# A change to a kernel

A Trainium2 kernel in raw Bass for eight cores. Each change is traced through the code before it is run; then its result is given, and at the end why.

## The inputs

From the reference program:

~~~python
kernel_name = 'mk_seq_postln_d1_jaxref_4096_dffe32'
def setup_inputs(seed: int = 0):
    np.random.seed(seed)
    _w = jnp.asarray
    def _L0_attn_setup():
        import jax, jax.numpy as jnp
        import numpy as np
        EMB_DIM = 4096
        N_HEADS = 32
        QKV_DIM = EMB_DIM // N_HEADS
        B, S = (4, 4096)
        key = jax.random.key(seed)
        ks = jax.random.split(key, 7)
        std = 1.0 / np.sqrt(EMB_DIM)
        x = jax.random.normal(ks[0], (B, S, EMB_DIM), dtype=jnp.float32)
        Wq = jax.random.normal(ks[1], (EMB_DIM, QKV_DIM, N_HEADS), dtype=jnp.float32) * std
        bq = jnp.zeros((QKV_DIM, N_HEADS), dtype=jnp.float32)
        Wk = jax.random.normal(ks[2], (EMB_DIM, QKV_DIM, 1), dtype=jnp.float32) * std
        bk = jnp.zeros((QKV_DIM, 1), dtype=jnp.float32)
        Wv = jax.random.normal(ks[3], (EMB_DIM, QKV_DIM, 1), dtype=jnp.float32) * std
        bv = jnp.zeros((QKV_DIM, 1), dtype=jnp.float32)
        return {'x': x, 'Wq': Wq, 'bq': bq, 'Wk': Wk, 'bk': bk, 'Wv': Wv, 'bv': bv}
    _L0_attn_in = _L0_attn_setup()
    def _L0_ffn_setup():
        import jax, jax.numpy as jnp
        import numpy as np
        SCALING = 32.0 / 16.0
        key = jax.random.key(seed)
        ks = jax.random.split(key, 7)
        B, T, D, O, R, E = (4, 2048, 4096, 4096, 16, 8)
        x = jax.random.normal(ks[0], (B, T, D), dtype=jnp.float32)
        base_W = jax.random.normal(ks[1], (O, D), dtype=jnp.float32) * D ** (-0.5)
        base_b = jax.random.normal(ks[2], (O,), dtype=jnp.float32) * 0.01
        router_W = jax.random.normal(ks[3], (2 * E - 1, D), dtype=jnp.float32) * D ** (-0.5)
        router_b = jax.random.normal(ks[4], (2 * E - 1,), dtype=jnp.float32) * 0.01
        A = jax.random.normal(ks[5], (E, R, D), dtype=jnp.float32) * D ** (-0.5)
        Bm = jax.random.normal(ks[6], (E, O, R), dtype=jnp.float32) * R ** (-0.5)
        assigned_idx = 0
        others = [i for i in range(E) if i != assigned_idx]
        expert_map = jnp.array([assigned_idx] * E + others, dtype=jnp.int32)
        return {'x': x, 'base_W': base_W, 'base_b': base_b, 'router_W': router_W, 'router_b': router_b, 'A': A, 'B': Bm, 'expert_map': expert_map}
    _L0_ffn_in = _L0_ffn_setup()
    _d = {
        "L0_attn_x": _L0_attn_in["x"],
        "L0_attn_Wq": _L0_attn_in["Wq"],
        "L0_attn_bq": _L0_attn_in["bq"],
        "L0_attn_Wk": _L0_attn_in["Wk"],
        "L0_attn_bk": _L0_attn_in["bk"],
        "L0_attn_Wv": _L0_attn_in["Wv"],
        "L0_attn_bv": _L0_attn_in["bv"],
        "L0_ffn_base_W": _L0_ffn_in["base_W"],
        "L0_ffn_base_b": _L0_ffn_in["base_b"],
        "L0_ffn_router_W": _L0_ffn_in["router_W"],
        "L0_ffn_router_b": _L0_ffn_in["router_b"],
        "L0_ffn_A": _L0_ffn_in["A"],
        "L0_ffn_B": _L0_ffn_in["B"],
        "L0_ffn_expert_map": _L0_ffn_in["expert_map"],
    }
    _x0 = _d["L0_attn_x"]
    _d["L0_attn_x"] = jax.random.normal(jax.random.fold_in(jax.random.key(seed), 1), (2, 8192, 4096), dtype=_x0.dtype)
    del _x0
    return _d
~~~

## The kernel

This version passes the check below. Parts that the changes do not touch are left out, as marked.

~~~python
from contextlib import ExitStack
import numpy as np
import ml_dtypes
import concourse.bass as bass
import concourse.mybir as mybir
from concourse.bass_utils import run_bass_kernel_spmd
F32 = mybir.dt.float32
BF16 = mybir.dt.bfloat16
I32 = mybir.dt.int32
AF = mybir.ActivationFunctionType
ALU = mybir.AluOpType
AX = mybir.AxisListType
NT = 2048
T = 16
NCH = 32
D = 4096
NHS = 16
HW = 256
SCALE_Q = 1.0 / float(np.sqrt(128.0))
EPS = 1e-5
NQP = 64
AHEAD = 7
SUMMED = 11
NSTEP = 8 * T
ZCOLS = 13 * HW
NJ = 6
def bf(a):
    return np.ascontiguousarray(a).astype(ml_dtypes.bfloat16)
class Sem:
    def __init__(self, nc, st, name):
        self.h = st.enter_context(nc.semaphore(name))
        self.n = 0
    def inc(self, instr, amount=1):
        instr.then_inc(self.h, amount)
        self.n += amount
        return self.n
class Ring:
    def __init__(self, nc, st, name, r):
        self.s = [Sem(nc, st, f"{name}{i}") for i in range(r)]
        self.r = r
        self.i = 0
    def issue(self, eng, out, in_):
        self.s[self.i % self.r].inc(eng.dma_start(out, in_), 16)
        self.i += 1
    def landed(self, eng, i):
        eng.wait_ge(self.s[i % self.r].h, 16 * (i // self.r + 1))
def ahead_order():
    order = [(0, 0), (0, 1), (1, 0), (1, 1)]
    for t in range(2, 12):
        order += [(0, t), (1, t)]
    order += [(0, t) for t in range(12, 16)]
    order += [(1, t) for t in range(12, 16)]
    for h in range(2, AHEAD):
        order += [(h, t) for t in range(T)]
    return order
def gemm_mms(n):
    return 18 + n % 2
def beside_order():
    per = sum(gemm_mms(n) for n in range(NSTEP)) / NSTEP
    total = sum(gemm_mms(n) for n in range(NSTEP)) // NCH
    left = {h: list(range(T)) for h in range(AHEAD, 12)}
    order = []
    h = AHEAD
    for j in range(total):
# ... lines 65 to 74 left out
BESIDE, REST = beside_order()
JOBS = [("z", h, t, False) for h, t in ahead_order()]
NA = len(JOBS)
JOBS += [("z", h, t, o) for h, t, o in BESIDE]
NB = len(JOBS)
AFTER = [("z", 11, t, True) for t in REST[:4]]
# ... lines 81 to 88 left out
NJOB = len(JOBS)
RAW = {(h, t): not o for kind, h, t, o in JOBS if kind == "z"}
FIRST, FINAL = {}, {}
RAWEND = {}
STORE = {}
BY_ACT, BY_DVE, BY_AR = {}, {}, {}
for _k, (_kind, _h, _t, _o) in enumerate(JOBS):
# ... lines 96 to 98 left out
        STORE[_k] = len(STORE)
# ... lines 100 to 103 left out
    elif _kind == "d":
        BY_DVE[_k] = len(BY_DVE)
    else:
        BY_AR[_k] = len(BY_AR)
NSTORE = len(STORE)
SLOT = {h: h % 2 for h in range(14)}
SLOT[14], SLOT[15] = 2, 0
TURN = {}
for _h in range(NHS):
    TURN[_h] = sum(1 for g in range(_h) if SLOT[g] == SLOT[_h])
START = np.concatenate([[0], np.cumsum([gemm_mms(n) for n in range(NSTEP)])]).tolist()
def done_step(k):
    e = (k - NA + 1) * NCH
    return next(n for n in range(NSTEP) if START[n + 1] >= e)
W_BEFORE = {4: 10, 5: 24, 6: 38, 7: 52}
W_TILE = {h: (done_step(FINAL[h - 2]) + 2) // 8 + 1 for h in (9, 10, 11, 12)}
assert max(W_TILE.values()) < T, W_TILE
SUM_AT = {9: W_TILE[9] + 1, 10: W_TILE[10] + 1}
def row_home(t):
    return t if t < 6 else t - 6
SLOTS_U = (4, 10, 16, 22, 28)
SLOTS_V = (8, 20)
def build_program():
    nc = bass.Bass("TRN2", target_bir_lowering=False, dynamic_dma_scratch_size=4096)
    def dram(name, shape, dt=F32, kind="ExternalInput"):
        return nc.dram_tensor(name, shape, dt, kind=kind).ap()
# ... lines 130 to 132 left out
    wv_d = dram("wv", [128, NCH, 128])
# ... lines 134 to 144 left out
    z_d = dram("z", [NT, ZCOLS], BF16, "Internal")
    p = np.arange(128)
    eye = np.eye(128, dtype=np.float32)
# ... lines 148 to 156 left out
    iota_h = nc.inline_tensor(bf(np.tile(io.reshape(1, 120), (128, 1))), "c_iota")
    st = ExitStack()
    with st:
        st.enter_context(nc.allow_low_precision(reason="sums in float32, rounded once as stored"))
        mk = lambda name: Sem(nc, st, name)
        base0 = ((nc.sbuf_base + 31) // 32) * 32
        top = nc.sbuf_usable_end
        mem = {}
        def place(at, *what):
            for name, n, dt in what:
                sz = n * (2 if dt is BF16 else 4)
                mem[name] = nc.alloc_sbuf_tensor_at(name, [128, n], dt, offset=at)
                at += (sz + 31) // 32 * 32
            assert at <= top, (what[-1][0], at, top)
            return at
        at = place(base0, ("xT", T * D, BF16))
        wat = at
        at = place(at, ("w0", NCH * HW, BF16), ("w1", NCH * HW, BF16))
        at = place(at, ("wr", SUMMED * HW, BF16), ("std", T, F32), ("ep2", T, F32),
                   ("bn2", T * 54, F32), ("mv2", 2 * T, F32), ("ln2", T, F32), ("rs2", T, F32), ("nmn", T, F32),
                   ("nm2", T, F32))
        regQ = at
        at = place(regQ, ("qk", T * 256, BF16))
        place(regQ, *[(f"wqs{i}", 2048, BF16) for i in range(4)])
        regT = at
        at = place(regT + 8192, ("wqk", NCH * 258, BF16), ("wv", NCH * 128, BF16),
                   ("biasqk", 256, F32))
        regV = at
        at = place(regV, ("vT", NT, BF16), *[(f"zo{i}", HW, BF16) for i in range(4)])
        b1 = place(regT, ("qe0", 2048, BF16), ("qe1", 2048, BF16), ("p0", 2048, BF16),
                   ("p1", 2048, BF16), ("dmask", 2048, BF16),
                   ("vm0", 512, BF16), ("vm1", 512, BF16),
                   *[(f"km{i}{x}", 128, BF16) for i in range(2) for x in range(2)],
                   ("qm0", 128, BF16), ("qm1", 128, BF16))
        b1 = place(b1, ("nm", 128, BF16), ("nmsw", 128, BF16), ("tq0", 128, BF16),
                   ("tq1", 128, BF16), ("t1q", 128, F32), ("e0", 128, F32), ("e1", 128, F32),
                   ("ou0", 128, F32), ("ou1", 128, F32), ("rc", 64, F32), ("kmx", 1, F32),
                   ("kmn", 1, F32), ("onef", 128, F32), ("oneb", 128, BF16), ("sxb", 128, F32),
                   ("sq", 2048, BF16))
        assert b1 <= regV, (b1, regV)
        place(at, ("sr0", 512, BF16), ("sr1", 512, BF16), ("idm", 128, BF16), ("idf", 128, F32),
              ("sel", 6, F32), ("sxn", T, F32), ("var1", T, F32), ("lnv", T, F32),
              ("rst", T, F32), ("epsc", 1, F32), ("bvc", 1, F32), ("bqc", 1, F32),
# ... lines 200 to 219 left out
        rows = [nc.alloc_sbuf_tensor_at(f"row{t}", [128, D], BF16,
                                        offset=base0 + row_home(t) * D * 2).ap() for t in range(T)]
        y8 = [nc.alloc_sbuf_tensor_at(f"y8_{q}", [128, 512], F32,
                                      offset=base0 + 10 * D * 2 + q * 2048).ap() for q in range(8)]
        pS = [st.enter_context(nc.psum_tensor(f"pS{i}", [128, 1024], F32)).ap() for i in range(2)]
        pN = st.enter_context(nc.psum_tensor("pN", [128, 512], F32)).ap()
        pM = st.enter_context(nc.psum_tensor("pM", [128, 512], F32)).ap()
        pF = [st.enter_context(nc.psum_tensor(f"pF{i}", [128, 512], F32)).ap() for i in range(2)]
# ... lines 228 to 230 left out
        W = [m[f"w{i}"].rearrange("p (c n) -> p c n", c=NCH) for i in range(3)]
        wqk = m["wqk"].rearrange("p (c n) -> p c n", c=NCH)
        wv = m["wv"].rearrange("p (c n) -> p c n", c=NCH)
# ... lines 234 to 236 left out
        vT, WRt, idm, idf = m["vT"], m["wr"], m["idm"], m["idf"]
        QE = [m["qe0"], m["qe1"]]
        PB = [m["p0"], m["p1"]]
        KM = [[m["km00"], m["km01"]], [m["km10"], m["km11"]]]
        QM = [m["qm0"], m["qm1"]]
        low_, high_ = m["sel"][:, 0:1], m["sel"][:, 1:2]
        m4_ = [m["sel"][:, 2 + j:3 + j] for j in range(4)]
        def oT(t):
            return qk[:, t, 0:128]
        def hwT(t):
            return qk[:, t, 128:256]
        def slab(h, lo, hi):
            if h in (13, 14):
                return bass.AP(w12h, (h - 13) * (w12n - NCH * HW) + lo * HW,
                               [[w12n, 128], [HW, hi - lo], [1, HW]])
            return W[SLOT[h]][:, lo:hi, :]
        def w12(c):
            return bass.AP(w12h, c * HW, [[w12n, 128], [w12n - NCH * HW, 2], [1, HW]])
        s_id = mk("s_id"); s_bq = mk("s_bq"); s_bqr = mk("s_bqr"); s_scr = mk("s_scr")
        s_bqk = mk("s_bqk"); s_bv = mk("s_bv"); s_kv = mk("s_kv"); s_one = mk("s_one")
        s_x = [mk(f"s_x{t}") for t in range(T)]
        s_x0 = [mk(f"s_x0_{j}") for j in range(4)]
        s_w = [[mk(f"s_w{i}_{j}") for j in range(4)] for i in range(3)]
        r_wq = Ring(nc, st, "s_wq", 4)
        s_wqr = mk("s_wqr")
        s_wr = mk("s_wr")
        s_eye = mk("s_eye")
        s_g = mk("s_g"); s_ge = mk("s_ge"); s_gd = mk("s_gd"); s_ga = mk("s_ga")
        s_bd = mk("s_bd")
        r_z = Ring(nc, st, "s_z", 4)
        s_q = mk("s_q"); s_qe = mk("s_qe"); s_vq = mk("s_vq"); s_ve = mk("s_ve")
        s_c2 = mk("s_c2"); s_pz = mk("s_pz")
        s_km = mk("s_km"); s_vm = mk("s_vm"); s_qx = mk("s_qx"); s_s = mk("s_s")
        s_ex = mk("s_ex"); s_nd = mk("s_nd"); s_xt = mk("s_xt"); s_tr = mk("s_tr")
        s_dv = mk("s_dv"); s_mn = mk("s_mn"); s_sx = mk("s_sx"); s_ot = mk("s_ot"); s_fold = mk("s_fold")
        s_sq = mk("s_sq"); s_vr = mk("s_vr"); s_vs = mk("s_vs"); s_lnv = mk("s_lnv")
        s_std = mk("s_std"); s_v = mk("s_v")
        s_ar = mk("s_ar"); s_bt = mk("s_bt"); s_c3 = mk("s_c3"); s_b8 = mk("s_b8")
        s_nmx = mk("s_nmx"); s_er = mk("s_er"); s_hw = mk("s_hw"); s_ht = mk("s_ht")
        s_hte = mk("s_hte")
        s_u = mk("s_u"); s_vv = mk("s_vv"); s_ue = mk("s_ue"); s_vve = mk("s_vve")
        s_c = mk("s_c"); s_ct = mk("s_ct"); s_ca = mk("s_ca")
        s_row = [[mk(f"s_row{t}_{i}") for i in range(2)] for t in range(T)]
        s_mv = mk("s_mv"); s_l2 = mk("s_l2"); s_r2 = mk("s_r2"); s_n2 = mk("s_n2")
        s_y = mk("s_y"); s_yv = mk("s_yv"); r_y = Ring(nc, st, "s_yd", 3); r_y8 = Ring(nc, st, "s_y8", 8)
        def w_landed(eng, h, j):
            eng.wait_ge(s_w[SLOT[h]][j].h, 16 * (TURN[h] + 1))
        def evicted(eng, k):
            if k in BY_ACT:
                eng.wait_ge(s_ge.h, BY_ACT[k] + 1)
            elif k in BY_DVE:
                eng.wait_ge(s_gd.h, BY_DVE[k] + 1)
            else:
                eng.wait_ge(s_ga.h, BY_AR[k] + 1)
        def corr_jobs(t):
            if t < 2:
                return range(0)
            return range(min(7 * (t - 2), NJ * T), min(7 * (t - 1), NJ * T))
        with nc.Block() as blk:
            @blk.gpsimd
            def _(g):
                def load_w(h):
                    s = SLOT[h]
                    if h >= 2 and h != 14:
                        before = [x for x in range(h) if SLOT[x] == s][-1]
                        g.wait_ge(s_g.h, FINAL[before] + 1)
                        if before < SUMMED:
                            g.wait_ge(s_wr.h, 4 * (before + 1))
                    for j in range(4):
                        s_w[s][j].inc(g.dma_start(slab(h, 8 * j, 8 * j + 8),
                                                  wt_d[h, :, 8 * j:8 * j + 8, :]), 16)
# ... lines 308 to 312 left out
                s_x[1].inc(g.dma_start(xT[:, 1, :, :], xt_d[1]), 16)
                load_w(1)
                for t in range(2, T):
                    s_x[t].inc(g.dma_start(xT[:, t, :, :], xt_d[t]), 16)
                s_one.inc(g.memset(wqk[:, :, 256:257], 1.0))
                load_w(2)
                for half in range(2):
                    cs = slice(16 * half, 16 * half + 16)
                    s_kv.inc(g.dma_start(wqk[:, cs, 128:256], wk_d[:, cs, :]), 16)
                    s_kv.inc(g.dma_start(wv[:, cs, :], wv_d[:, cs, :]), 16)
                load_w(3)
                for i in range(NQP):
                    for h in W_BEFORE:
                        if W_BEFORE[h] == i:
                            load_w(h)
                    if i >= 4:
                        g.wait_ge(s_wqr.h, i - 3)
                    c, half = i // 2, i % 2
                    r_wq.issue(g, m[f"wqs{i % 4}"], wq_d[c, :, half * 2048:half * 2048 + 2048])
                load_w(8)
                g.wait_ge(s_qe.h, T)
                g.wait_ge(s_ve.h, 4)
                s_pz.inc(g.memset(m["onef"], -1.0 / 128))
# ... lines 336 to 343 left out
                def km(a):
                    if a >= 2:
                        g.wait_ge(s_s.h, 8 * (a - 1))
                    k_ = qk[:, a, 128:256]
                    s_km.inc(g.tensor_scalar(out=KM[a % 2][0], in0=k_, scalar1=low_, scalar2=high_,
                                             op0=ALU.mult, op1=ALU.add))
                    s_km.inc(g.tensor_scalar(out=KM[a % 2][1], in0=k_, scalar1=high_, scalar2=low_,
                                             op0=ALU.mult, op1=ALU.add))
                def vm(H):
                    a, hf = H // 2, H % 2
                    if H >= 2:
                        g.wait_ge(s_nd.h, 4 * (H - 1))
                    dst = bass.AP(mem[f"vm{H % 2}"], 0, [[512, 128], [132, 4], [32, 4], [1, 4]])
                    src = vT[:, a * 128:a * 128 + 128].rearrange(
                        "p (g f s j) -> p f s g j", g=4, f=2, s=4)[:, hf]
                    s_vm.inc(g.tensor_copy(dst, src))
# ... lines 360 to 371 left out
                for half in range(2):
                    cs = slice(16 * half, 16 * half + 16)
                    s_ar.inc(g.dma_start(arw[:, cs, :], ar_d[:, cs, :]), 16)
                s_bt.inc(g.dma_start(m["btb"], bt_d), 16)
                s_b8.inc(g.dma_start(m["bb8"], bb_d.unsqueeze(0).to_broadcast([128, D])), 16)
                load_w(13)
                g.wait_ge(s_ga.h, T)
                g.wait_ge(s_hw.h, T)
                load_w(14)
                load_w(15)
                for i in range(NJ * T):
                    t, j = i // NJ, i % NJ
                    if j == 0:
                        g.wait_ge(s_row[t][0].h, 16)
                    if j == 3:
                        g.wait_ge(s_row[t][1].h, 16)
                    g.wait_ge(s_ct.h, i + 1)
                    piece = rows[t][:, j * 512:j * 512 + 512]
                    s_ca.inc(g.tensor_tensor(piece, m[f"tm{i % 2}"], piece, ALU.add))
            @blk.sync
            def _(sy):
# ... lines 393 to 395 left out
                s_bq.inc(sy.dma_start(m["bqs"], bq_d), 16)
                s_bv.inc(sy.dma_start(m["bvc"], bv_d.unsqueeze(1)), 16)
                sy.wait_ge(s_bqr.h, 1)
                s_scr.inc(sy.dma_start(scr_b.unsqueeze(1), m["bqc"]), 16)
                sy.wait_ge(s_scr.h, 16)
                s_bqk.inc(sy.dma_start(m["biasqk"][:, 0:128],
                                       scr_b.unsqueeze(0).to_broadcast([128, 128])), 16)
                s_bqk.inc(sy.dma_start(m["biasqk"][:, 128:256],
                                       bk_d.unsqueeze(0).to_broadcast([128, 128])), 16)
                def store_z(k):
                    kind, h, t, o = JOBS[k]
                    evicted(sy, k)
                    r_z.issue(sy, z_d[t * 128:t * 128 + 128, h * HW:h * HW + HW],
                              m[f"zo{STORE[k] % 4}"])
                for k in range(NA):
                    store_z(k)
                sy.wait_ge(s_qe.h, T)
                sy.wait_ge(s_ve.h, 4)
                s_c2.inc(sy.dma_start(m["dmask"], dmask_h.ap()), 16)
                for k in range(NA, NB):
                    store_z(k)
                sy.wait_ge(s_nd.h, NSTEP)
# ... lines 418 to 420 left out
                for k in range(NB, NJOB):
                    if k in STORE:
                        store_z(k)
                for i in range(NSTORE - 4, NSTORE):
                    r_z.landed(sy, i)
                def load_row(t):
                    if t < 6:
                        sy.wait_ge(s_vv.h, t + 1)
                    elif t < 12:
                        sy.wait_ge(s_y.h, 8 * (t - 6) + 8)
                    else:
                        sy.wait_ge(s_vv.h, t - 5)
                    r = slice(t * 128, t * 128 + 128)
                    s_row[t][0].inc(sy.dma_start(rows[t][:, 0:1536], z_d[r, 0:1536]), 16)
                    s_row[t][1].inc(sy.dma_start(rows[t][:, 1536:ZCOLS], z_d[r, 1536:ZCOLS]), 16)
                def store_y(t):
                    for q in range(8):
                        dst = y_d[t * 128:t * 128 + 128, q * 512:q * 512 + 512]
                        if t < 12:
                            sy.wait_ge(s_y.h, 8 * t + q + 1)
                            r_y.issue(sy, dst, m[f"yo{(8 * t + q) % 3}"])
                        elif t < T - 1:
                            sy.wait_ge(s_y.h, 8 * t + q + 1)
                            r_y8.issue(sy, dst, y8[q])
                        else:
                            if q % 2 == 0:
                                sy.wait_ge(s_y.h, 8 * t + q // 2 + 1)
                            else:
                                sy.wait_ge(s_yv.h, q // 2 + 1)
                            r_y8.issue(sy, dst, y8[q])
# ... lines 451 to 462 left out
            def _(te):
                def mm(k, c):
                    kind, h, t, o = JOBS[k]
                    out = pF[k % 2]
                    if c == 0:
                        if k < 32 and t > 0:
                            te.wait_ge(s_x[t].h, 16)
                        if k >= 2:
                            evicted(te, k - 2)
                        if o:
                            te.wait_ge(s_fold.h, t + 1)
                        if kind == "ar" and t == 0:
                            te.wait_ge(s_ar.h, 32)
                    if k == 0 and c % 8 == 0:
                        te.wait_ge(s_x0[c // 8].h, 16)
                    if h is not None and k == FIRST[h]:
                        if c % 8 == 0:
                            w_landed(te, h, c // 8)
                        if c == 2 * h:
                            te.wait_ge(s_eye.h, h + 1)
                    if kind == "ar":
                        ins = te.matmul(out[:, 0:143], xT[:, t, c, :], arw[:, c, :],
                                        start=(c == 0), stop=(c == NCH - 1))
                        if c == NCH - 1:
                            s_g.inc(ins)
                        return
                    ins = te.matmul(out[:, 0:HW], xT[:, t, c, :], W[SLOT[h]][:, c, :],
                                    start=(c == 0), stop=(kind == "z" and c == NCH - 1))
                    if c < NCH - 1:
                        return
                    if kind == "d":
                        if t == 0:
                            te.wait_ge(s_bt.h, 16)
                        te.wait_ge(s_hte.h, t + 1)
                        ins = te.matmul(out[:, 0:HW], hwT(t), m["btb"][:, h * HW:h * HW + HW],
                                        start=False, stop=True)
                    s_g.inc(ins)
                for k in range(NA):
                    for c in range(NCH):
                        mm(k, c)
                te.wait_ge(s_kv.h, 64)
                for gq in range(4):
                    bank = pN if gq % 2 == 0 else pM
                    if gq >= 2:
                        te.wait_ge(s_ve.h, gq - 1)
                    for c in range(NCH):
                        ins = te.matmul(bank.rearrange("p (t n) -> p t n", t=4), wv[:, c, :],
                                        xT[:, 4 * gq:4 * gq + 4, c, :],
                                        start=(c == 0), stop=(c == NCH - 1))
                    s_vq.inc(ins)
                te.wait_ge(s_wqr.h, NQP)
                te.wait_ge(s_one.h, 1)
                for t in range(T):
                    if t >= 2:
                        te.wait_ge(s_qe.h, t - 1)
                    for c in range(NCH):
                        ins = te.matmul(pS[t % 2][:, 0:257], xT[:, t, c, :], wqk[:, c, 0:257],
                                        start=(c == 0), stop=(c == NCH - 1))
                    s_q.inc(ins)
# ... lines 522 to 551 left out
                def turn_e(H):
                    te.wait_ge(s_xt.h, H + 1)
                    if H == 0:
                        te.wait_ge(s_id.h, 48)
                        te.wait_ge(s_ve.h, 4)
                    elif H % 2 == 0:
                        te.wait_ge(s_ot.h, H // 2)
                    elif H >= 3:
                        te.wait_ge(s_vs.h, H // 2)
                    else:
                        te.wait_ge(s_dv.h, 1)
                    s_tr.inc(te.transpose(pM[:, 0:128], m[f"e{H % 2}"], idf))
                def mean_o(a):
                    te.wait_ge(s_dv.h, 2 * a + 2)
                    te.wait_ge(s_sx.h, a + 1)
                    te.matmul(pM[:, 0:128], m["onef"], m[f"ou{a % 2}"], start=True, stop=False)
                    s_mn.inc(te.matmul(pM[:, 0:128], m["sxb"], idf, start=False, stop=True))
                def var_x(a, after):
                    te.wait_ge(s_sq.h, a + 1)
                    te.wait_ge(s_dv.h, after)
                    te.matmul(pM, m["oneb"], m["sr0"], start=True, stop=False)
                    s_vr.inc(te.matmul(pM, m["oneb"], m["sr1"], start=False, stop=True))
                def turn_h(t):
                    te.wait_ge(s_hw.h, t + 1)
                    if t >= 1:
                        te.wait_ge(s_hte.h, t)
                    else:
                        te.wait_ge(s_vs.h, T)
                    s_ht.inc(te.matmul(pM[:, 0:128], m[f"hb{t % 2}"], idm, start=True, stop=True))
# ... lines 581 to 675 left out
                def slot(t, q):
                    todo = corr_jobs(t)
                    if q < len(todo):
                        corr(todo[q])
# ... lines 680 to 688 left out
            def _(sc):
                def evict_z(k):
                    sc.wait_ge(s_g.h, k + 1)
                    i = STORE[k]
                    if i >= 4:
                        r_z.landed(sc, i - 4)
                    s_ge.inc(sc.activation(m[f"zo{i % 4}"], pF[k % 2][:, 0:HW], AF.Copy))
                for k in range(NA):
                    evict_z(k)
                sc.wait_ge(s_bv.h, 16)
                for gq in range(4):
                    sc.wait_ge(s_vq.h, gq + 1)
                    bank = pN if gq % 2 == 0 else pM
                    s_ve.inc(sc.activation(vT[:, gq * 512:gq * 512 + 512], bank, AF.Identity,
                                           bias=m["bvc"]))
                def expo(n):
                    sc.wait_ge(s_s.h, n + 1)
                    if n >= 2:
                        sc.wait_ge(s_nd.h, n - 1)
                    for x in range(2):
                        s_ex.inc(sc.activation(PB[n % 2][:, x * 1024:x * 1024 + 1024], pS[x],
                                               AF.Exp, scale=SCALE_Q))
                def deviation(a):
                    sc.wait_ge(s_vs.h, a + 1)
                    s_lnv.inc(sc.activation(m["lnv"][:, a:a + 1], m["var1"][:, a:a + 1], AF.Ln,
                                            bias=m["epsc"], scale=1.0 / D))
                    sc.wait_ge(s_lnv.h, a + 1)
                    s_std.inc(sc.activation(m["std"][:, a:a + 1], m["lnv"][:, a:a + 1], AF.Exp,
                                            scale=0.5))
                    s_std.inc(sc.activation(m["rst"][:, a:a + 1], m["lnv"][:, a:a + 1], AF.Exp,
                                            scale=-0.5))
# ... lines 720 to 729 left out
                def router_exp(t):
                    sc.wait_ge(s_nmx.h, t + 1)
                    s_er.inc(sc.activation(m[f"er{t % 2}"], m[f"lg{t % 2}"], AF.Exp,
                                           bias=m[f"nmx{t % 2}"], accum_out=m[f"sme{t % 2}"]))
                def copy_h(t):
                    sc.wait_ge(s_ht.h, t + 1)
                    s_hte.inc(sc.activation(hwT(t), pM[:, 0:128], AF.Copy))
                deviation(T - 2)
# ... lines 738 to 749 left out
                for t in range(T):
                    sc.wait_ge(s_mv.h, 2 * t + 2)
                    s_l2.inc(sc.activation(m["ln2"][:, t:t + 1], m["mv2"][:, 2 * t + 1:2 * t + 2],
                                           AF.Ln, bias=m["ep2"][:, t:t + 1]))
                    sc.wait_ge(s_l2.h, t + 1)
                    s_r2.inc(sc.activation(m["rs2"][:, t:t + 1], m["ln2"][:, t:t + 1], AF.Exp,
                                           scale=-0.5))
                    sc.wait_ge(s_r2.h, t + 1)
                    s_n2.inc(sc.activation(m["nm2"][:, t:t + 1], m["nmn"][:, t:t + 1], AF.Identity,
                                           scale=m["rs2"][:, t:t + 1]))
                    sc.wait_ge(s_n2.h, t + 1)
                    for q in range(8):
                        if t == T - 1 and q % 2 == 1:
# ... lines 763 to 768 left out
                        else:
                            if t == 12:
                                sc.wait_ge(s_vv.h, 12)
                            else:
                                r_y8.landed(sc, 8 * (t - 13) + q)
# ... lines 774 to 778 left out
            def _(v):
                def put(ins):
                    s_v.inc(ins)
                def own():
                    v.wait_ge(s_v.h, s_v.n)
                def eye(h):
                    w_landed(v, h, (2 * h) // 8)
                    if h == 0:
                        v.wait_ge(s_id.h, 48)
                    if h in (13, 14):
                        at_ = bass.AP(w12h, (h - 13) * (w12n - NCH * HW) + 2 * h * HW,
                                      [[w12n, 128], [HW + 128, 2], [1, 128]])
                    else:
                        at_ = bass.AP(mem[f"w{SLOT[h]}"], 2 * h * HW,
                                      [[NCH * HW, 128], [HW + 128, 2], [1, 128]])
                    s_eye.inc(v.tensor_tensor(at_, at_, idm.unsqueeze(1).to_broadcast([128, 2, 128]),
                                              ALU.add))
                def sum_w(h, j):
                    if j == 0:
                        v.wait_ge(s_eye.h, h + 1)
                        for q in range(4):
                            w_landed(v, h, q)
                    src = W[SLOT[h]][:, :, 64 * j:64 * j + 64].rearrange("p c n -> p n c")
                    s_wr.inc(v.reduce_sum(WRt[:, h * HW + 64 * j:h * HW + 64 * j + 64], src,
                                          axis=AX.X))
                v.memset(m["epsc"], EPS)
                v.wait_ge(s_bq.h, 16)
                s_bqr.inc(v.reduce_sum(m["bqc"], m["bqs"], axis=AX.X))
                for h in range(3):
                    eye(h)
                    for j in range(4):
                        sum_w(h, j)
                eye(3)
                for i in range(NQP):
                    c, half = i // 2, i % 2
                    r_wq.landed(v, i)
                    src = m[f"wqs{i % 4}"].rearrange("p (d h) -> p d h", h=32)
                    s_wqr.inc(v.reduce_sum(wqk[:, c, 64 * half:64 * half + 64], src, axis=AX.X))
                    if i < 4:
                        sum_w(3, i)
                    for h in W_BEFORE:
                        x = i - W_BEFORE[h] - 3
                        if x == 0:
                            eye(h)
                        if 1 <= x <= 4:
                            sum_w(h, x - 1)
                v.wait_ge(s_bqk.h, 32)
                v.wait_ge(s_wqr.h, NQP)
                for t in range(T):
                    v.wait_ge(s_q.h, t + 1)
                    put(v.tensor_scalar(out=m["sxn"][:, t:t + 1], in0=pS[t % 2][:, 256:257],
                                        scalar1=-1.0 / D, scalar2=None, op0=ALU.mult))
                    s_qe.inc(v.tensor_tensor(qk[:, t, :], pS[t % 2][:, 0:256], m["biasqk"],
                                             ALU.add))
                    if t == 3:
                        eye(8)
                    if t in (4, 7, 10, 13):
                        sum_w(8, (t - 4) // 3)
                v.wait_ge(s_qe.h, T)
                v.wait_ge(s_ve.h, 4)
                v.wait_ge(s_c2.h, 16)
                swap = [(x + 16) % 32 for x in range(32)]
                def prep(a):
                    q_, k_ = qk[:, a, 0:128], qk[:, a, 128:256]
                    put(v.tensor_reduce(m["kmx"], k_, axis=AX.X, op=ALU.max, negate=True))
                    put(v.tensor_reduce(m["kmn"], k_, axis=AX.X, op=ALU.min, negate=True))
                    own()
                    put(v.tensor_scalar(out=m["t1q"], in0=q_, scalar1=m["kmx"], scalar2=None,
                                        op0=ALU.mult))
                    own()
                    put(v.scalar_tensor_tensor(m["nm"], q_, m["kmn"], m["t1q"], ALU.mult, ALU.min))
                    own()
                    put(v.stream_shuffle(m["nmsw"], m["nm"], swap))
                    own()
                    put(v.tensor_scalar(out=m["tq0"], in0=m["nmsw"], scalar1=high_, scalar2=None,
                                        op0=ALU.mult))
                    put(v.tensor_scalar(out=m["tq1"], in0=m["nmsw"], scalar1=low_, scalar2=None,
                                        op0=ALU.mult))
                    own()
                    put(v.scalar_tensor_tensor(QM[0], q_, low_, m["tq0"], ALU.mult, ALU.add))
                    put(v.scalar_tensor_tensor(QM[1], q_, high_, m["tq1"], ALU.mult, ALU.add))
                def expand(a, hf):
                    own()
                    if a >= 1:
                        v.wait_ge(s_s.h, 8 * (a - 1) + 4 * hf + 4)
                    s_qx.inc(v.tensor_tensor(
                        QE[hf].rearrange("p (j d) -> p j d", j=16),
                        QM[hf].unsqueeze(1).to_broadcast([128, 16, 128]),
                        m["dmask"].rearrange("p (j d) -> p j d", j=16), ALU.mult))
                def extract(H):
                    e = m[f"e{H % 2}"]
                    v.wait_ge(s_nd.h, 4 * H + 4)
                    put(v.tensor_scalar(out=e, in0=pN[:, 0:128], scalar1=m4_[0], scalar2=None,
                                        op0=ALU.mult))
                    for j in range(1, 4):
                        own()
                        ins = v.scalar_tensor_tensor(e, pN[:, j * 128:j * 128 + 128], m4_[j], e,
                                                     ALU.mult, ALU.add)
                        if j < 3:
                            put(ins)
                        else:
                            s_xt.inc(ins)
# ... lines 881 to 894 left out
                def finish_o(a):
                    v.wait_ge(s_mn.h, a + 1)
                    s_ot.inc(v.tensor_tensor(oT(a), m[f"ou{a % 2}"], pM[:, 0:128], ALU.add))
                def fold(a):
                    v.wait_ge(s_ot.h, a + 1)
                    v.wait_ge(s_g.h, RAWEND[a] + 1)
                    s_fold.inc(v.tensor_tensor(xT[:, a, :, :], xT[:, a, :, :],
                                               oT(a).unsqueeze(1).to_broadcast([128, NCH, 128]),
                                               ALU.add))
# ... lines 904 to 925 left out
                def variance(a):
                    v.wait_ge(s_vr.h, a + 1)
                    own()
                    s_vs.inc(v.scalar_tensor_tensor(
                        m["sq"][:, 0:512].rearrange("p (c n) -> p c n", c=4),
                        pM.rearrange("p (c n) -> p c n", c=4), 1.0,
                        idm.unsqueeze(1).to_broadcast([128, 4, 128]), ALU.mult, ALU.mult,
                        accum_out=m["var1"][:, a:a + 1]))
                    v.wait_ge(s_vs.h, a + 1)
                    put(v.tensor_scalar(out=m["ep2"][:, a:a + 1], in0=m["var1"][:, a:a + 1],
                                        scalar1=EPS / D, scalar2=EPS * EPS, op0=ALU.mult,
                                        op1=ALU.add))
                prep(0)
                expand(0, 0)
                for a in range(T):
                    if a >= 1:
                        extract(2 * a - 1)
                    expand(a, 1)
# ... lines 944 to 1006 left out
                        m["w8"].unsqueeze(2).to_broadcast([128, 8, 16]), ALU.mult, ALU.mult))
                def evict_d(k):
                    kind, h, t, o = JOBS[k]
                    i = STORE[k]
                    v.wait_ge(s_g.h, k + 1)
                    r_z.landed(v, i - 4)
                    if t == 0:
                        v.wait_ge(s_b8.h, 16)
                    zo = m[f"zo{i % 4}"]
                    s_gd.inc(v.scalar_tensor_tensor(zo, m["bb8"][:, h * HW:h * HW + HW],
                                                    m["std"][:, t:t + 1], pF[k % 2][:, 0:HW],
                                                    ALU.mult, ALU.add))
                    v.wait_ge(s_gd.h, t + 1)
                    s_bd.inc(v.bn_stats(bn2[:, t, 36:42], zo))
                extract(2 * T - 1)
                div(2 * T - 1)
# ... lines 1023 to 1051 left out
                def norm(t):
                    own()
                    s_mv.inc(v.bn_aggr(m["mv2"][:, 2 * t:2 * t + 2], bn2[:, t, :]))
                    v.wait_ge(s_mv.h, 2 * t + 1)
                    s_mv.inc(v.tensor_scalar(out=m["nmn"][:, t:t + 1], in0=m["mv2"][:, 2 * t:2 * t + 1],
                                             scalar1=-1.0, scalar2=None, op0=ALU.mult))
                def corr_a(i):
                    t, j = i // NJ, i % NJ
                    v.wait_ge(s_c.h, i + 1)
                    if i >= 2:
                        v.wait_ge(s_ca.h, i - 1)
                    s_ct.inc(v.scalar_tensor_tensor(m[f"tm{i % 2}"], m["bb8"][:, j * 512:j * 512 + 512],
                                                    m["std"][:, t:t + 1], pC[i % 4],
                                                    ALU.mult, ALU.add))
                def corr_b(i):
                    t, j = i // NJ, i % NJ
                    v.wait_ge(s_ca.h, i + 1)
                    put(v.bn_stats(bn2[:, t, 6 * j:6 * j + 6], rows[t][:, j * 512:j * 512 + 512]))
                def end_u(t):
                    v.wait_ge(s_u.h, t + 1)
                    dst = rows[t][:, 13 * HW:15 * HW]
                    s_ue.inc(v.scalar_tensor_tensor(dst, m["bb8"][:, 13 * HW:15 * HW],
                                                    m["std"][:, t:t + 1], pF[t % 2],
                                                    ALU.mult, ALU.add))
                    v.wait_ge(s_ue.h, t + 1)
                    put(v.bn_stats(bn2[:, t, 42:48], dst))
                def end_v(t):
                    v.wait_ge(s_vv.h, t + 1)
                    dst = rows[t][:, 15 * HW:16 * HW]
                    s_vve.inc(v.scalar_tensor_tensor(dst, m["bb8"][:, 15 * HW:16 * HW],
                                                     m["std"][:, t:t + 1], pV[t % 2][:, 0:HW],
                                                     ALU.mult, ALU.add))
                    v.wait_ge(s_vve.h, t + 1)
                    put(v.bn_stats(bn2[:, t, 48:54], dst))
                def home_free(t):
                    if t < 6:
                        v.wait_ge(s_vv.h, t + 1)
                    elif t < 12:
                        v.wait_ge(s_y.h, 8 * (t - 6) + 8)
                    else:
                        v.wait_ge(s_vv.h, t - 5)
# ... lines 1093 to 1134 left out
    wv = np.asarray(inputs["L0_attn_Wv"], np.float32).reshape(128, 32, 128)
# ... lines 1136 to 1153 left out
def kernel(**inputs):
    x, shared = _stage(inputs)
    nc = build_program()
    in_maps = []
    for c in range(8):
        xc = x[c * NT:(c + 1) * NT]
        xt = np.ascontiguousarray(xc.reshape(T, 128, 32, 128).transpose(0, 3, 2, 1))
        in_maps.append(dict(shared, xt=xt.reshape(T, 128, D)))
    res = run_bass_kernel_spmd(nc, in_maps, core_ids=list(range(8)))
    out = np.concatenate([np.asarray(res.results[c]["y"]) for c in range(8)], axis=0)
    out = out.reshape(16384, 32, 128).transpose(0, 2, 1)
    return np.ascontiguousarray(out).reshape(2, 8192, D).astype(np.float32)
~~~

## The check

Each version is built for the chip and then run in the instruction-level simulator with its race detector on. The run must end, and the outputs must be finite and agree with the reference within bounds. A version can fail by a data race, a semaphore race, a deadlock, NaN or inf, wrong values, a read of memory that it has not written, or a refusal by the build. The simulator fills memory that was never written with NaN and refuses most reads of bytes that still belong to an earlier tile.

## Change 1, to the kernel above

~~~diff
--- before.py
+++ after.py
@@ -48,6 +48,7 @@
     order = [(0, 0), (0, 1), (1, 0), (1, 1)]
     for t in range(2, 12):
         order += [(0, t), (1, t)]
+    assert len(order) == 24
     order += [(0, t) for t in range(12, 16)]
     order += [(1, t) for t in range(12, 16)]
     for h in range(2, AHEAD):
@@ -115,7 +116,9 @@
 def done_step(k):
     e = (k - NA + 1) * NCH
     return next(n for n in range(NSTEP) if START[n + 1] >= e)
-W_BEFORE = {4: 10, 5: 24, 6: 38, 7: 52}
+W_BEFORE = {2: 2, 3: 7, 4: 20, 5: 32, 6: 45}
+V_AFTER = {7: 0, 15: 1, 28: 2, 31: 3}
+NZA = 8
 W_TILE = {h: (done_step(FINAL[h - 2]) + 2) // 8 + 1 for h in (9, 10, 11, 12)}
 assert max(W_TILE.values()) < T, W_TILE
 SUM_AT = {9: W_TILE[9] + 1, 10: W_TILE[10] + 1}
@@ -182,7 +185,9 @@
         at = place(regT + 8192, ("wqk", NCH * 258, BF16), ("wv", NCH * 128, BF16),
                    ("biasqk", 256, F32))
         regV = at
-        at = place(regV, ("vT", NT, BF16), *[(f"zo{i}", HW, BF16) for i in range(4)])
+        at = place(regV, ("vT", NT, BF16))
+        place(at, *[(f"za{i}", HW, BF16) for i in range(NZA)])
+        at = place(at, *[(f"zo{i}", HW, BF16) for i in range(4)])
         b1 = place(regT, ("qe0", 2048, BF16), ("qe1", 2048, BF16), ("p0", 2048, BF16),
                    ("p1", 2048, BF16), ("dmask", 2048, BF16),
                    ("vm0", 512, BF16), ("vm1", 512, BF16),
@@ -253,7 +258,7 @@
         def w12(c):
             return bass.AP(w12h, c * HW, [[w12n, 128], [w12n - NCH * HW, 2], [1, HW]])
         s_id = mk("s_id"); s_bq = mk("s_bq"); s_bqr = mk("s_bqr"); s_scr = mk("s_scr")
-        s_bqk = mk("s_bqk"); s_bv = mk("s_bv"); s_kv = mk("s_kv"); s_one = mk("s_one")
+        s_bqk = mk("s_bqk"); s_bv = mk("s_bv"); s_kv = mk("s_kv"); s_wv = mk("s_wv"); s_one = mk("s_one")
         s_x = [mk(f"s_x{t}") for t in range(T)]
         s_x0 = [mk(f"s_x0_{j}") for j in range(4)]
         s_w = [[mk(f"s_w{i}_{j}") for j in range(4)] for i in range(3)]
@@ -264,6 +269,7 @@
         s_g = mk("s_g"); s_ge = mk("s_ge"); s_gd = mk("s_gd"); s_ga = mk("s_ga")
         s_bd = mk("s_bd")
         r_z = Ring(nc, st, "s_z", 4)
+        r_za = Ring(nc, st, "s_za", NZA)
         s_q = mk("s_q"); s_qe = mk("s_qe"); s_vq = mk("s_vq"); s_ve = mk("s_ve")
         s_c2 = mk("s_c2"); s_pz = mk("s_pz")
         s_km = mk("s_km"); s_vm = mk("s_vm"); s_qx = mk("s_qx"); s_s = mk("s_s")
@@ -276,7 +282,7 @@
         s_hte = mk("s_hte")
         s_u = mk("s_u"); s_vv = mk("s_vv"); s_ue = mk("s_ue"); s_vve = mk("s_vve")
         s_c = mk("s_c"); s_ct = mk("s_ct"); s_ca = mk("s_ca")
-        s_row = [[mk(f"s_row{t}_{i}") for i in range(2)] for t in range(T)]
+        s_row = [[mk(f"s_row{t}_{i}") for i in range(2)] for t in range(6)]
         s_mv = mk("s_mv"); s_l2 = mk("s_l2"); s_r2 = mk("s_r2"); s_n2 = mk("s_n2")
         s_y = mk("s_y"); s_yv = mk("s_yv"); r_y = Ring(nc, st, "s_yd", 3); r_y8 = Ring(nc, st, "s_y8", 8)
         def w_landed(eng, h, j):
@@ -314,13 +320,14 @@
                 load_w(1)
                 for t in range(2, T):
                     s_x[t].inc(g.dma_start(xT[:, t, :, :], xt_d[t]), 16)
-                s_one.inc(g.memset(wqk[:, :, 256:257], 1.0))
-                load_w(2)
+                    if t == 3:
+                        for half in range(2):
+                            cs = slice(16 * half, 16 * half + 16)
+                            s_wv.inc(g.dma_start(wv[:, cs, :], wv_d[:, cs, :]), 16)
                 for half in range(2):
                     cs = slice(16 * half, 16 * half + 16)
                     s_kv.inc(g.dma_start(wqk[:, cs, 128:256], wk_d[:, cs, :]), 16)
-                    s_kv.inc(g.dma_start(wv[:, cs, :], wv_d[:, cs, :]), 16)
-                load_w(3)
+                s_one.inc(g.memset(wqk[:, :, 256:257], 1.0))
                 for i in range(NQP):
                     for h in W_BEFORE:
                         if W_BEFORE[h] == i:
@@ -329,6 +336,7 @@
                         g.wait_ge(s_wqr.h, i - 3)
                     c, half = i // 2, i % 2
                     r_wq.issue(g, m[f"wqs{i % 4}"], wq_d[c, :, half * 2048:half * 2048 + 2048])
+                load_w(7)
                 load_w(8)
                 g.wait_ge(s_qe.h, T)
                 g.wait_ge(s_ve.h, 4)
@@ -382,9 +390,9 @@
                 for i in range(NJ * T):
                     t, j = i // NJ, i % NJ
                     if j == 0:
-                        g.wait_ge(s_row[t][0].h, 16)
+                        g.wait_ge(s_row[t % 6][0].h, 16 * (t // 6 + 1))
                     if j == 3:
-                        g.wait_ge(s_row[t][1].h, 16)
+                        g.wait_ge(s_row[t % 6][1].h, 16 * (t // 6 + 1))
                     g.wait_ge(s_ct.h, i + 1)
                     piece = rows[t][:, j * 512:j * 512 + 512]
                     s_ca.inc(g.tensor_tensor(piece, m[f"tm{i % 2}"], piece, ALU.add))
@@ -405,8 +413,8 @@
                 def store_z(k):
                     kind, h, t, o = JOBS[k]
                     evicted(sy, k)
-                    r_z.issue(sy, z_d[t * 128:t * 128 + 128, h * HW:h * HW + HW],
-                              m[f"zo{STORE[k] % 4}"])
+                    ring, zo = (r_za, f"za{k % NZA}") if k < NA else (r_z, f"zo{(STORE[k] - NA) % 4}")
+                    ring.issue(sy, z_d[t * 128:t * 128 + 128, h * HW:h * HW + HW], m[zo])
                 for k in range(NA):
                     store_z(k)
                 sy.wait_ge(s_qe.h, T)
@@ -421,7 +429,9 @@
                 for k in range(NB, NJOB):
                     if k in STORE:
                         store_z(k)
-                for i in range(NSTORE - 4, NSTORE):
+                for i in range(NA - NZA, NA):
+                    r_za.landed(sy, i)
+                for i in range(NSTORE - NA - 4, NSTORE - NA):
                     r_z.landed(sy, i)
                 def load_row(t):
                     if t < 6:
@@ -431,8 +441,8 @@
                     else:
                         sy.wait_ge(s_vv.h, t - 5)
                     r = slice(t * 128, t * 128 + 128)
-                    s_row[t][0].inc(sy.dma_start(rows[t][:, 0:1536], z_d[r, 0:1536]), 16)
-                    s_row[t][1].inc(sy.dma_start(rows[t][:, 1536:ZCOLS], z_d[r, 1536:ZCOLS]), 16)
+                    s_row[t % 6][0].inc(sy.dma_start(rows[t][:, 0:1536], z_d[r, 0:1536]), 16)
+                    s_row[t % 6][1].inc(sy.dma_start(rows[t][:, 1536:ZCOLS], z_d[r, 1536:ZCOLS]), 16)
                 def store_y(t):
                     for q in range(8):
                         dst = y_d[t * 128:t * 128 + 128, q * 512:q * 512 + 512]
@@ -497,12 +507,10 @@
                         ins = te.matmul(out[:, 0:HW], hwT(t), m["btb"][:, h * HW:h * HW + HW],
                                         start=False, stop=True)
                     s_g.inc(ins)
-                for k in range(NA):
-                    for c in range(NCH):
-                        mm(k, c)
-                te.wait_ge(s_kv.h, 64)
-                for gq in range(4):
+                def values(gq):
                     bank = pN if gq % 2 == 0 else pM
+                    if gq == 0:
+                        te.wait_ge(s_wv.h, 32)
                     if gq >= 2:
                         te.wait_ge(s_ve.h, gq - 1)
                     for c in range(NCH):
@@ -510,6 +518,12 @@
                                         xT[:, 4 * gq:4 * gq + 4, c, :],
                                         start=(c == 0), stop=(c == NCH - 1))
                     s_vq.inc(ins)
+                for k in range(NA):
+                    for c in range(NCH):
+                        mm(k, c)
+                    if k in V_AFTER:
+                        values(V_AFTER[k])
+                te.wait_ge(s_kv.h, 32)
                 te.wait_ge(s_wqr.h, NQP)
                 te.wait_ge(s_one.h, 1)
                 for t in range(T):
@@ -689,18 +703,30 @@
             def _(sc):
                 def evict_z(k):
                     sc.wait_ge(s_g.h, k + 1)
-                    i = STORE[k]
-                    if i >= 4:
-                        r_z.landed(sc, i - 4)
-                    s_ge.inc(sc.activation(m[f"zo{i % 4}"], pF[k % 2][:, 0:HW], AF.Copy))
-                for k in range(NA):
-                    evict_z(k)
-                sc.wait_ge(s_bv.h, 16)
-                for gq in range(4):
+                    if k < NA:
+                        zo = m[f"za{k % NZA}"]
+                        if k >= NZA:
+                            r_za.landed(sc, k - NZA)
+                    else:
+                        i = STORE[k] - NA
+                        zo = m[f"zo{i % 4}"]
+                        if i == 0:
+                            for x in range(NA - NZA, NA):
+                                r_za.landed(sc, x)
+                        if i >= 4:
+                            r_z.landed(sc, i - 4)
+                    s_ge.inc(sc.activation(zo, pF[k % 2][:, 0:HW], AF.Copy))
+                def evict_v(gq):
+                    if gq == 0:
+                        sc.wait_ge(s_bv.h, 16)
                     sc.wait_ge(s_vq.h, gq + 1)
                     bank = pN if gq % 2 == 0 else pM
                     s_ve.inc(sc.activation(vT[:, gq * 512:gq * 512 + 512], bank, AF.Identity,
                                            bias=m["bvc"]))
+                for k in range(NA):
+                    evict_z(k)
+                    if k in V_AFTER:
+                        evict_v(V_AFTER[k])
                 def expo(n):
                     sc.wait_ge(s_s.h, n + 1)
                     if n >= 2:
@@ -804,24 +830,22 @@
                 v.memset(m["epsc"], EPS)
                 v.wait_ge(s_bq.h, 16)
                 s_bqr.inc(v.reduce_sum(m["bqc"], m["bqs"], axis=AX.X))
-                for h in range(3):
-                    eye(h)
+                eye(0)
+                eye(1)
+                for h in range(2):
                     for j in range(4):
                         sum_w(h, j)
-                eye(3)
                 for i in range(NQP):
+                    for h in W_BEFORE:
+                        if W_BEFORE[h] == i:
+                            eye(h)
                     c, half = i // 2, i % 2
                     r_wq.landed(v, i)
                     src = m[f"wqs{i % 4}"].rearrange("p (d h) -> p d h", h=32)
                     s_wqr.inc(v.reduce_sum(wqk[:, c, 64 * half:64 * half + 64], src, axis=AX.X))
-                    if i < 4:
-                        sum_w(3, i)
                     for h in W_BEFORE:
-                        x = i - W_BEFORE[h] - 3
-                        if x == 0:
-                            eye(h)
-                        if 1 <= x <= 4:
-                            sum_w(h, x - 1)
+                        if 0 <= i - W_BEFORE[h] < 4:
+                            sum_w(h, i - W_BEFORE[h])
                 v.wait_ge(s_bqk.h, 32)
                 v.wait_ge(s_wqr.h, NQP)
                 for t in range(T):
@@ -830,11 +854,17 @@
                                         scalar1=-1.0 / D, scalar2=None, op0=ALU.mult))
                     s_qe.inc(v.tensor_tensor(qk[:, t, :], pS[t % 2][:, 0:256], m["biasqk"],
                                              ALU.add))
-                    if t == 3:
+                    if t == 2:
+                        eye(7)
+                    if t == 10:
                         eye(8)
-                    if t in (4, 7, 10, 13):
-                        sum_w(8, (t - 4) // 3)
+                    if t in (3, 5, 7, 9):
+                        sum_w(7, (t - 3) // 2)
+                    if t in (11, 13, 15):
+                        sum_w(8, (t - 11) // 2)
                 v.wait_ge(s_qe.h, T)
+                for i in range(NA - NZA, NA):
+                    r_za.landed(v, i)
                 v.wait_ge(s_ve.h, 4)
                 v.wait_ge(s_c2.h, 16)
                 swap = [(x + 16) % 32 for x in range(32)]
@@ -937,6 +967,7 @@
                                         op1=ALU.add))
                 prep(0)
                 expand(0, 0)
+                sum_w(8, 3)
                 for a in range(T):
                     if a >= 1:
                         extract(2 * a - 1)
@@ -1007,7 +1038,7 @@
                         m["w8"].unsqueeze(2).to_broadcast([128, 8, 16]), ALU.mult, ALU.mult))
                 def evict_d(k):
                     kind, h, t, o = JOBS[k]
-                    i = STORE[k]
+                    i = STORE[k] - NA
                     v.wait_ge(s_g.h, k + 1)
                     r_z.landed(v, i - 4)
                     if t == 0:
~~~

### Trace

1. Diff in order.
 - `ahead_order`: an assert, `len(order) == 24`.
 - `W_BEFORE` becomes `{2: 2, 3: 7, 4: 20, 5: 32, 6: 45}`; `V_AFTER` and `NZA = 8` are new.
 - Eight buffers `za0..7` are placed over `zo0..3` and what follows.
 - New `s_wv` and ring `r_za`; `s_row` shrinks from 16 pairs to 6.
 - gpsimd: wv loads follow x tile 3, the memset of column 256 follows wk, `load_w(2)` and `load_w(3)` enter the wq loop, `load_w(7)` follows it; row waits use `t % 6`.
 - sync: stores split between `r_za` and `r_z`; final waits and `load_row` semaphores follow.
 - tensor: `values(gq)` runs inside the NA loop; `s_kv` is waited at 32.
 - scalar: `evict_z` is split, and `evict_v` interleaved.
 - vector: eyes and sums are rescheduled, `r_za` is waited, `sum_w(8, 3)` follows `expand(0, 0)`, and `evict_d` has a new index.

2. Does the assert hold? Four entries plus 2·10 give 24. Then k=24..27 are (0,12..15), k=28..31 are (1,12..15), and heads 2..6 take 32..111, so NA=112.

3. Are the x tiles present for `values`? At k=7 the job is (1,3), so tiles 0..3 have been waited. At k=15 the tile is 2+11//2=7. After k=28 tiles 8..11 were met by k=23. After k=31 tiles 12..15 were met at k=24..27. `mm` makes these waits on the same queue (`k < 32 and t > 0`), tile 0 through `s_x0`. wv: two DMAs of 16 on `s_wv`, waited at 32. wk: two on `s_kv`, waited at 32. These totals are exact.

4. Banks pN and pM: gq=2 writes pN after `s_ve >= 1`, gq=3 writes pM after `s_ve >= 2`. ACT runs `evict_z(7)`, then `evict_v(0)`, and so on. Could PE and ACT block each other? `mm(9)` waits for eviction of job 7, which ACT performs before `evict_v(0)`; that in turn needs `s_vq >= 1`, issued by PE right after job 7. `values(2)` needs only the eviction at k=7. The bias wait on `s_bv` rests on a sync DMA issued ahead of every store. No cycle. The pF groups are not interrupted, since `values` runs after a whole job and in other banks.

5. za memory. Each buffer is 256·2=512 bytes, so eight take 4096. zo0..3 take 2048, and the next `place` puts sr0 and sr1 there, 1024 each, 2048 in all. So za4..7 cover sr0 and sr1 exactly, and idm starts at za7's end. idm, read by `eye(0)`, is thus untouched. No space is added.

6. za ring. Job k waits `r_za.landed(sc, k - 8)` before overwriting za[k%8]: k=8 waits s_za0 at 16, k=111 waits store 103 on s_za7 at 16·13=208. A store is issued only after `evicted`, so each slot has one DMA in flight. zo's first BESIDE use (`i == 0`) waits stores 104..111, at 224 each, so all aliasing DMA reads are finished. For sr, vector makes the same eight waits before `prep(0)`. The writer of sr0/sr1 is in `squares`, which is left out; `s_sq` orders its PE reader.

7. Indices after the split: all first 112 jobs are z, so STORE[k]=k there. `(STORE[k] - NA) % 4` appears in `store_z`, and ACT and `evict_d` use `STORE[k] - NA`. r_z's counter starts at 0 on job 112. `landed(i - 4)` therefore names the right slot and value. The final sync waits cover both rings before z_d is read back.

8. Weight loads. g at i=2 runs `load_w(2)`: FINAL[0]=27, so `s_g >= 28`, and `s_wr >= 4`. PE needs only weights 0 and 1, eyes 0 and 1, x and wv for those jobs, and all those DMAs were issued before the loop. Vector does eye 0, eye 1 and eight sums unconditionally, then items 0 and 1, then `eye(2)` at i=2, for which g has issued w2. At i=7 `load_w(3)` needs `s_g >= 32` and `s_wr >= 8`: both come free of w3.

9. Middle and last loads: i=20 needs s_g 48 and s_wr 12 (sums of head 2 at i=2..5; jobs 32..47 need eye 2). i=32 needs 64 and 16 (sums at 7..10). i=45 needs 80 and 20 (sums at 20..23). `load_w(7)` needs 96 and 24 (sums at 32..35), `load_w(8)` needs 112 and 28 (sums at 45..48). Each threshold is reached by work that needs only earlier loads. `eye` at i on vector is behind the load g issues at the same i, so the wq ring cannot stall it.

10. Q phase: `eye(7)` at t=2 and `eye(8)` at t=10 wait for loads issued without any need of `s_qe`. Sums of 7 at t=3,5,7,9, of 8 at 11,13,15, and the fourth after `expand(0, 0)`. The s_wr order stays by head, so a later load's 36 means head 8 is summed. `expand(0, 0)` waits on no PE score, hence the last sum cannot close a cycle.

11. wqk column 256 is disjoint from columns 128:256, and PE waits `s_one`. vT and wv are written earlier; the placed neighbours shown leave vT alone (`assert b1 <= regV`). The later overlay of wv is behind `s_ve >= 4`. Placement in lines 200 to 219 is not seen.

12. s_row reuse: can row t+6 increment while row t is awaited? Rows 6..11 wait `s_y >= 8 * (t - 6) + 8`, which follows row t-6's corrections and so gpsimd's waits. Row 12 reuses row 6's pair, yet its own wait is only `s_vv >= 7`. Sharing one semaphore between two DMAs in flight would be unsafe where the earlier one's count is waited for alone, as for row 6 here; the Trainium skill warns that partial increments of the later one can fill the earlier wait.

13. What orders row 12 behind row 6? The call order of `load_row` and `store_y` is in the omitted lines 451 to 462. If `store_y(6)` precedes `load_row(12)`, its `s_y` waits up to 56 order the pair. `store_y(0)` must precede `load_row(6)` anyway, because the yo ring of three needs stores to reach s_y 8. The same alternation would close row 12. Pacing does not press for earlier loading: row 6 is corrected in step 7 (jobs 35..41), row 12 from step 12 (jobs 70..76). No printed line shows a hoisted load.

14. Weighing: no cycle, alias fault or wrong count follows from the printed lines. The riskiest new access is za4..7 over sr0/sr1, closed by `r_za.landed(v, i)`; the remaining doubt is the shared s_row pair for rows 12..15, which would be a semaphore race if loads were hoisted. The forecast is a pass.

Verdict before the run: it passes the check (chance of passing: 77 in 100).

### Result

The version passed the check. It also gave the right result on a Trainium2 chip.

## Why change 1 passed

A near version failed with a data race:

~~~text
RaceCondition: Single-core race (core 0)
WRITE(wqs2_58) without proper synchronization with prior op READ(za0_60) that updates s_za0 to 32, but this WRITE only waited on s_za0 >= 16. Both are SDMA packets (numbered per (queue, engine) ring, over the whole run, in the order their producers registered them): prior is packets on HWDGE queue of SP (qSPDynamicHW) engines 0,1,2,3,4,5,6,7,8,9,10,11,12,13,14,15 (#24 on engine 0); current is packets on SWDGE queue 0 (qPoolDynamic) engines 0,1,2,3,4,5,6,7,8,9,10,11,12,13,14,15 (#37 on engine 0): different DMA queues, and nothing but a waited semaphore orders packets across queues. Remedy: wait [cut]
[cut]
~~~

From that version to this one:

~~~diff
--- before.py
+++ after.py
@@ -119,5 +119,5 @@
 W_BEFORE = {2: 2, 3: 7, 4: 20, 5: 32, 6: 45}
 V_AFTER = {7: 0, 15: 1, 28: 2, 31: 3}
-NZA = 16
+NZA = 8
 W_TILE = {h: (done_step(FINAL[h - 2]) + 2) // 8 + 1 for h in (9, 10, 11, 12)}
 assert max(W_TILE.values()) < T, W_TILE
@@ -183,9 +183,10 @@
         place(regQ, *[(f"wqs{i}", 2048, BF16) for i in range(4)])
         regT = at
-        place(regT, *[(f"za{i}", HW, BF16) for i in range(NZA)])
         at = place(regT + 8192, ("wqk", NCH * 258, BF16), ("wv", NCH * 128, BF16),
                    ("biasqk", 256, F32))
         regV = at
-        at = place(regV, ("vT", NT, BF16), *[(f"zo{i}", HW, BF16) for i in range(4)])
+        at = place(regV, ("vT", NT, BF16))
+        place(at, *[(f"za{i}", HW, BF16) for i in range(NZA)])
+        at = place(at, *[(f"zo{i}", HW, BF16) for i in range(4)])
         b1 = place(regT, ("qe0", 2048, BF16), ("qe1", 2048, BF16), ("p0", 2048, BF16),
                    ("p1", 2048, BF16), ("dmask", 2048, BF16),
@@ -710,4 +711,7 @@
                         i = STORE[k] - NA
                         zo = m[f"zo{i % 4}"]
+                        if i == 0:
+                            for x in range(NA - NZA, NA):
+                                r_za.landed(sc, x)
                         if i >= 4:
                             r_z.landed(sc, i - 4)
~~~

The easiest place to break is where the early store buffers sit. `place(regQ, *[(f"wqs{i}", 2048, BF16) for i in range(4)])` takes 16384 bytes, while `qk` takes 8192. So wqs2 and wqs3 fill the 8192 bytes from regT, the gap that `regT + 8192` leaves below wqk.

The near version put sixteen za buffers (8192 bytes) exactly there, with za0 at the start of wqs2. Its message names that pair: a load into wqs2 against the store reading za0 that lifts `s_za0` to 32. In a ring of 16 that is store 16. The load is likely the one at i=2. It follows `load_w(2)`, whose wait for `s_g` 28 implies evictions through job 25. Those include job 16's wait for store 0 (`s_za0` 16), but nothing that waits for store 16.

The passing version puts eight za buffers after vT, over zo0..3, sr0 and sr1, clear of wqs. The new sharing with zo0..3 is closed on scalar by the `for x in range(NA - NZA, NA)` loop of `r_za.landed(sc, x)` before the first zo write. Vector runs the same waits before `prep(0)`. The rule comes from the message: only a waited semaphore orders packets across queues. The DMA page agrees: the full increment shows that the data landed.

The trace in hindsight. The forecast was right. Steps 5 and 6 decided it: the aliases counted in bytes (4096 over 2048 plus 2048), then stores 104..111 waited at 224 by both scalar and vector. The trace never noted that wqs2 and wqs3 extend past regT, the hazard of the near version; the passing version's placement of za after vT excludes it. Step 6 left the sr0/sr1 writer to the unseen `squares`, step 11 left lines 200 to 219 unseen, and step 13 guessed the order of `load_row` and `store_y` from left-out lines. The pass settles these for the simulator's run, including row 12's reuse of row 6's `s_row` pair; the chip run gave the right result.

To carry over. When a change places DMA store buffers over existing SBUF regions, add up every buffer sharing those bytes, including one that spills past its region's name, and check that each later writer waits, itself or through a chain of other engines' waits, for the last store's full count.
